# A change to a kernel

A Trainium2 kernel in raw Bass. Each change is traced through the code before it is run; then its result is given, and at the end why.

## The inputs

From the reference program:

~~~python
kernel_name = 'mk_seq_postln_d1_jaxref_r8_a663a2'
~~~

The reference program's inputs, by name, type and shape:

~~~text
L0_attn_x: float32 [1, 2048, 256]
L0_attn_Wq: float32 [256, 256]
L0_attn_Wkv_down: float32 [256, 64]
L0_attn_Wk_up: float32 [64, 256]
L0_attn_Wv_up: float32 [64, 256]
L0_ffn_gate_w: float32 [16, 256]
L0_ffn_w1: float32 [16, 176, 256]
L0_ffn_w2: float32 [16, 256, 176]
L0_ffn_w3: float32 [16, 176, 256]
L0_ffn_sw1: float32 [352, 256]
L0_ffn_sw2: float32 [256, 352]
L0_ffn_sw3: float32 [352, 256]
~~~

## The kernel

This version passes the check below. Parts that the changes do not touch are left out, as marked.

~~~python
from contextlib import ExitStack
from itertools import product
import numpy as np
import concourse.bass as bass
from concourse import mybir
F32 = mybir.dt.float32
F32R = mybir.dt.float32r
BF16 = mybir.dt.bfloat16
I32 = mybir.dt.int32
U32 = mybir.dt.uint32
ALU = mybir.AluOpType
ACT = mybir.ActivationFunctionType
AX = mybir.AxisListType
P = 128
HEADS, DH, LATENT = 16, 16, 64
NOPE = DH // 4
ROPE_D = DH - NOPE
THETA = 10000.0
EPS = 1e-5
CH = 512
TPC = CH // P
GH = 4
UNITS_PER_CHUNK = HEADS // GH
SPLIT = 3 * DH
STACK = 2 * SPLIT
ROWS = STACK + 2
NEG = -3.0e38
PARTS = ((0, 0), (0, 1), (1, 0))
BANKS_A_STEP = (5.44, 4.48, 3.88, 3.90)
MAX_AHEAD = 3
JOBS_A_STEP = 1
ROPE_AHEAD = 7
SHARED_BANKS = ((1, 3), (2,))
SCORE_BANKS = 3
TURN_BANKS = 4
LAST_MAX_BANKS = TURN_BANKS - 1
RAW_BUFS = 2
PROB_BUFS = 3
def build_attention(nc, t, x1_dram):
    S, E = t["x"].shape
    NCH = S // CH
    UNITS = NCH * UNITS_PER_CHUNK
    KT = E // P
    SCALE = 1.0 / float(np.sqrt(DH))
# ... lines 45 to 49 left out
    def max_banks(u):
        c = u // UNITS_PER_CHUNK
        return [(u, h, i, kb) for h in range(GH) for i in range(TPC) for kb in range(c)] + \
               [(u, h, n, c) for h in range(GH) for n in range(len(SHARED_BANKS) + 1)]
    def bank_parts(bank):
        u, h, n, kb = bank
        if kb < u // UNITS_PER_CHUNK:
            return [(n, 0, CH, 0)]
        if n == 0:
            return [(i, i * P, P, i * P) for i in range(TPC)]
        starts = np.cumsum([0] + [i * P for i in SHARED_BANKS[n - 1]])
        return [(i, 0, i * P, int(at)) for i, at in zip(SHARED_BANKS[n - 1], starts)]
    def projection_jobs(c):
        return [("latent", c, 0), ("rope", c, 0), ("rope", c, 1), ("rope", c, 2), ("rope", c, 3),
                ("value", c, 0), ("value", c, 1), ("rope", c, 4), ("rope", c, 5), ("rope", c, 6), ("rope", c, 7)]
    NS = len(steps)
    END = NS + 6
# ... lines 67 to 71 left out
    def room(s):
        return int(filled[s + 1]) - int(filled[s])
    at = NS
    for u in reversed(range(UNITS)):
        at = min(at, first_step[u] - MAX_AHEAD)
# ... lines 77 to 83 left out
    at = NS
# ... lines 85 to 94 left out
        after = last_bank_at[u] + 1 if last_bank_at[u] >= 0 else -1
# ... lines 96 to 124 left out
    def quarters(items, n=4):
        return [items[len(items) * k // n:len(items) * (k + 1) // n] for k in range(n)]
# ... lines 127 to 144 left out
    kq_dram = nc.dram_tensor("kq_split", (NCH, 4, 2, 3, DH * GH, CH), F32, kind="Internal").ap()
    with ExitStack() as ctx:
        def sb(name, shape, dt=F32):
            return ctx.enter_context(nc.sbuf_tensor(name, shape, dt))
        def ps(name, shape):
            return ctx.enter_context(nc.psum_tensor(name, shape, F32))
        def sem(name):
            return ctx.enter_context(nc.semaphore(name))
        k_stack = sb("k_stack", [ROWS, HEADS // 2, S], F32R)
# ... lines 154 to 167 left out
        kq_stage = sb("kq_stage", [P, 2, 2, CH], F32R)
# ... lines 169 to 187 left out
        OFF_Q, OFF_D, OFF_K, OFF_V = 0, 1024, 1280, 1792
# ... lines 189 to 197 left out
        kq_stored = [sem("k_stored"), sem("q_stored")]
# ... lines 199 to 218 left out
        kq_ready = sem("kq_ready")
# ... lines 220 to 229 left out
        LAST = GH * first_step[UNITS - 1]
        def score_bank(n):
            k = (n - LAST) % (SCORE_BANKS + LAST_MAX_BANKS)
            if n < LAST or k < SCORE_BANKS:
                return scores[:, (n if n < LAST else LAST + k) % SCORE_BANKS]
            return turn_ps[:, k - SCORE_BANKS]
        def bank_of(turn):
            return turn_ps[:, turn_bank[turn]]
        def wait_read(eng, job):
            if job in by_act:
                eng.wait_ge(act_read, by_act[job])
            else:
                eng.wait_ge(dve_read, by_dve[job])
        def rotate(eng, op, job, link):
            c, n = job[1:]
            k = 8 * c + n
            cols = slice(256 * (n % 2), 256 * (n % 2) + 256)
            if n == 0:
                eng.wait_ge(rope_loaded, 16 * (c + 1))
            eng.wait_ge(act_read, by_act[job])
            if k:
                eng.wait_ge(roped_ready, k)
            link(op.tensor_tensor(by_cos[:], rope_raw[:, k % RAW_BUFS, 0:256], rope[:, 0, cols], ALU.mult))
            link(op.tensor_tensor(by_sin[:], rope_raw[:, k % RAW_BUFS, 256:512], rope[:, 1, cols], ALU.mult))
            if k >= 2:
                eng.wait_ge(kq_ready, k - 1)
            op.tensor_tensor(roped[:, k % 2], by_cos[:], by_sin[:], ALU.add).then_inc(roped_ready, 1)
        @block.sync
        def _(sp):
            sp.dma_start(w_raw[:, OFF_D:OFF_K].rearrange("p (k n) -> p k n", k=KT),
                         t["w_down"].rearrange("(k p) n -> p k n", p=P)).then_inc(w_loaded[0], 16)
            sp.dma_start(x_raw[:], t["xT"][:, 0:CH].rearrange("(k p) n -> p k n", p=P)).then_inc(x_loaded, 16)
            def load_q(u):
                c, g = divmod(u, UNITS_PER_CHUNK)
                m, j0 = g // 2, GH * (g % 2)
                if u == 0:
                    sp.wait_ge(zeros_low, 1)
                if u == 2:
                    sp.wait_ge(zeros_high, 1)
                if u:
                    sp.wait_ge(q_stacked, 16 * 2 * u)
                if u >= 4:
                    sp.wait_ge(pe_scores, GH * first_step[u - 3])
                for par in range(2):
                    src = kq_dram[c, 2 * m + 1, par].rearrange("copy (d j) n -> (copy d) j n", j=GH)
                    sp.dma_start(q_stack[par * SPLIT:(par + 1) * SPLIT, u % 4, par::2, :].bitcast(F32),
                                 src[:, j0 // 2:j0 // 2 + 2, :]).then_inc(q_stacked, 16)
            def load_chunk(c):
                sp.wait_ge(x_ready, c)
                sp.dma_start(x_raw[:], t["xT"][:, c * CH:(c + 1) * CH].rearrange("(k p) n -> p k n", p=P))\
                    .then_inc(x_loaded, 16)
            def load_tables(c):
                sp.wait_ge(roped_ready, 8 * c)
                sp.dma_start(rope[:], t["rope"][:, :, c * CH:(c + 1) * CH]).then_inc(rope_loaded, 16)
            def store_piece(c, n):
                piece = 4 * c + n
                m, is_q = n // 2, n % 2
                sp.wait_ge(kq_ready, 2 * (piece + 1))
                for two in range(2):
                    rows = slice(two * (P // 2), (two + 1) * (P // 2))
                    for copy, part in enumerate((0, 1, 0) if is_q else (0, 0, 1)):
                        sp.dma_start(kq_dram[c, n, two, copy], kq_stage[rows, piece % 2, part].bitcast(F32))\
                          .then_inc(kq_stored[is_q], 16)
                if is_q:
                    sp.wait_ge(kq_stored[0], 16 * 6 * (piece // 2 + 1))
                    if piece > 1:
                        sp.wait_ge(k_stacked, 16 * (piece // 2))
                    sp.dma_start(k_stack[0:STACK, 4 * m:4 * m + 4, c * CH:(c + 1) * CH].bitcast(F32),
                                 kq_dram[c, n - 1].rearrange("two copy (d j) n -> (two copy d) j n", j=GH)).then_inc(k_stacked, 16)
                    sp.wait_ge(kq_stored[1], 16 * 6 * (piece // 2 + 1))
            load_chunk(1)
            for s in range(-1, END):
                for job in aux_at[s]:
                    if job[0] == "rope" and job[2] % 2:
                        store_piece(job[1], job[2] // 2)
                        if job[1] == 0 and job[2] % 4 == 3:
                            load_q(job[2] // 4 * 2)
                            load_q(job[2] // 4 * 2 + 1)
                        if job[2] == 3 and 0 < job[1] < NCH - 1:
                            load_chunk(job[1] + 1)
                        if job[2] == 7 and job[1] + 1 < NCH:
                            load_tables(job[1] + 1)
                for u in range(4, UNITS):
                    if q_load_at[u] == s:
                        load_q(u)
            sp.wait_ge(x1_stored, 16 * NCH)
        @block.gpsimd
        def _(pool):
            chain = [0]
            def link(ins):
                chain[0] += 1
                ins.then_inc(pool_chain, 1)
                pool.wait_ge(pool_chain, chain[0])
            def split(hi, lo, src, done):
                link(nc.gpsimd.tensor_scalar(hi, src, 1.0, 0.0, ALU.mult, ALU.add))
                nc.gpsimd.tensor_tensor(lo, src, hi.bitcast(F32), ALU.subtract).then_inc(done, 1)
            def split_x(c):
                pool.wait_ge(x_loaded, 16 * (c + 1))
                pool.wait_ge(pe_aux, aux_no[("rope", c - 1, 7)])
                split(x_split[:, 0], x_split[:, 1], x_raw[:], x_ready)
                pool.wait_ge(x_ready, c + 1)
            def load_tokens(c):
                pool.dma_start(x_tok[:], t["x"][c * CH:(c + 1) * CH, :].rearrange("(i p) n -> p i n", p=P))\
                    .then_inc(tok_loaded, 16)
            nc.gpsimd.memset(q_stack[0:STACK, 0:2].bitcast(F32), 0.0).then_inc(zeros_low, 1)
            link(nc.gpsimd.memset(k_stack[STACK:ROWS, :, 0:CH].bitcast(F32), 1.0))
            link(nc.gpsimd.memset(ident[:], 0.0))
            link(nc.gpsimd.affine_select(out=ident[:], in_=ident[:], compare_op=ALU.not_equal, fill=1.0, base=0,
                                         pattern=[[-1, P]], channel_multiplier=1))
            nc.gpsimd.tensor_copy(ident_b[:], ident[:]).then_inc(consts_ready, 1)
            for c in range(1, NCH):
                pool.dma_start(k_stack[STACK:ROWS, :, c * CH:(c + 1) * CH].bitcast(F32),
                               k_stack[STACK:ROWS, :, 0:CH].bitcast(F32)).then_inc(ones_ready, 16)
            link(nc.gpsimd.memset(mask_b[:], 0.0))
            nc.gpsimd.affine_select(out=mask_b[:], in_=mask_b[:], compare_op=ALU.is_ge, fill=NEG, base=0,
                                    pattern=[[-1, P]], channel_multiplier=1).then_inc(consts_ready, 1)
            link(nc.gpsimd.memset(power[:], -0.5))
            def split_rope(c, n):
                k = 8 * c + n
                if c:
                    rotate(pool, nc.gpsimd, ("rope", c, n), link)
                pool.wait_ge(roped_ready, k + 1)
                piece = k // 2
                if piece >= 2 and n % 2 == 0:
                    pool.wait_ge(kq_stored[piece % 2], 16 * 6 * (piece // 2))
                cols = slice(256 * (n % 2), 256 * (n % 2) + 256)
                split(kq_stage[:, piece % 2, 0, cols], kq_stage[:, piece % 2, 1, cols], roped[:, k % 2], kq_ready)
            def inverse_deviation(c):
                pool.wait_ge(var_ready, c + 1)
                nc.gpsimd.tensor_tensor(rstd[:], var_eps[:], power[:], ALU.pow).then_inc(rstd_ready, 1)
                pool.wait_ge(x1_ready, c + 1)
                pool.dma_start(x1_dram[c * CH:(c + 1) * CH, :].rearrange("(p i) n -> p i n", p=P), summed[:])\
                    .then_inc(x1_stored, 16)
                if c + 1 < NCH:
                    load_tokens(c + 1)
            def split_jobs(jobs):
                for job in jobs:
                    if job[0] == "rope":
                        split_rope(job[1], job[2])
            def mask(s):
                u, b = steps[s]
                c = u // UNITS_PER_CHUNK
                if b < TPC * c:
                    return
                off = P * (b - TPC * c)
                pool.wait_ge(exp_done, GH * (s + 1))
                v = probs[:, s % PROB_BUFS, :, off:off + P]
                nc.gpsimd.affine_select(out=v, in_=v, compare_op=ALU.is_ge, fill=0.0, base=0,
                                        pattern=[[0, GH], [1, P]], channel_multiplier=-1).then_inc(mask_done, 1)
            split_jobs(aux_at[-1][:len(projection_jobs(0))])
# ... lines 380 to 394 left out
        def _(act):
# ... lines 396 to 405 left out
            def high_of_second_chunk():
                act.wait_ge(x_loaded, 16 * 2)
                act.wait_ge(pe_aux, aux_no[("rope", 0, 7)])
                act.wait_ge(x_ready, 1)
                nc.scalar.activation(x_split[:, 0], x_raw[:], ACT.Copy).then_inc(hi_ready, 1)
            def store_maxima(u):
                wait_read(act, ("maxima", u))
                if u:
                    act.wait_ge(m_stacked, 32 * u)
                for part in range(2):
                    act.dma_start(q_stack[STACK + part:STACK + part + 1, u % 4].rearrange("o h n -> o (h n)").bitcast(F32),
                                  m_rows[:, u % 2, part, :].bitcast(F32)).then_inc(m_stacked, 16)
            def read_aux(job):
                kind, c, n = job
                act.wait_ge(pe_aux, aux_no[job])
                if kind == "rope":
# ... lines 422 to 424 left out
                    nc.scalar.activation(rope_raw[:, k % RAW_BUFS], bank_of(job), ACT.Copy,
                                         scale=SCALE if (n // 2) % 2 else 1.0).then_inc(act_read, 1)
                else:
                    nc.scalar.activation(v_ones[:, TPC * c + 2 * n:TPC * c + 2 * n + 2, :, 0:DH],
                                         bank_of(job).rearrange("p (t h d) -> p t h d", t=2, h=HEADS), ACT.Copy)\
                      .then_inc(act_read, 1)
            def run_jobs(jobs):
                for job in jobs:
                    if job == ("rope", 0, 7):
                        high_of_second_chunk()
                    if job in by_act:
                        read_aux(job)
                    elif job[0] == "maxima":
                        store_maxima(job[1])
            def copy_output(u):
                act.wait_ge(pe_pv, first_step[u + 1])
                if u:
                    act.wait_ge(pe_aux, aux_no[("out", u - 1)])
                nc.scalar.activation(out_t[:], pv_ps[:], ACT.Copy).then_inc(pv_done, 1)
# ... lines 444 to 462 left out
        def _(pe):
            def bank_free(turn):
                before = turn_before[turn]
                if before in max_no:
                    pe.wait_ge(max_done, max_no[before])
                elif before:
                    wait_read(pe, before)
                return bank_of(turn)
            def projection(job):
# ... lines 472 to 484 left out
                elif kind == "rope":
# ... lines 486 to 490 left out
                    if c == 0 and n < 3:
                        pe.wait_ge(w_ready, 3 if n == 2 else 2)
                    aux = bank_free(job)
                    for partner in range(2):
# ... lines 495 to 547 left out
            def max_unit(u):
                c, g = divmod(u, UNITS_PER_CHUNK)
                pe.wait_ge(k_stacked, 16 * (2 * c + g // 2 + 1))
                pe.wait_ge(q_stacked, 16 * 2 * (u + 1))
# ... lines 552 to 590 left out
            def run_banks(banks):
                for bank in banks:
                    if bank[1:] == (0, 0, 0):
                        max_unit(bank[0])
                    max_bank(bank)
            def before_scores():
                for job in aux_at[-1]:
                    if job[0] == "maxima":
                        pe.wait_ge(consts_ready, 2)
                        run_banks(m for m in max_at[-1] if m[0] == job[1])
                    run_aux(job)
                run_banks(m for m in max_at[-1] if last_bank_at[m[0]] >= 0)
# ... lines 603 to 616 left out
        def _(dve):
            chain = [0]
            def link(ins):
                chain[0] += 1
                ins.then_inc(dve_chain, 1)
                dve.wait_ge(dve_chain, chain[0])
# ... lines 623 to 650 left out
            def fold_maxima(u):
                c = u // UNITS_PER_CHUNK
                dve.wait_ge(max_done, max_no[max_banks(u)[-1]])
                if u >= 2:
                    dve.wait_ge(pe_aux, aux_no[("maxima", u - 2)])
                nc.vector.tensor_reduce(mx_row[:, u % 2, :], mx[:, u % 2, :, 0:c + 2], AX.X, ALU.max)\
                  .then_inc(mx_ready, 1)
# ... lines 658 to 680 left out
            def normalise(job):
                u = job[1]
                c, g = divmod(u, UNITS_PER_CHUNK)
                v = bank_of(job).rearrange("p (i h d) -> p i h d", i=TPC, h=GH)
                if u:
                    dve.wait_ge(dve_read, by_dve[("out", u - 1)])
                link(nc.vector.reciprocal(recip[:], v[:, :, :, DH]))
                a = attn[:, :, g * GH * DH:(g + 1) * GH * DH].rearrange("p i (h d) -> p i h d", h=GH)
                nc.vector.tensor_tensor(a, v[:, :, :, 0:DH],
                                        recip[:].unsqueeze(3).to_broadcast([P, TPC, GH, DH]), ALU.mult)\
                  .then_inc(dve_read, 1)
            def variance(c):
# ... lines 693 to 703 left out
                link(last)
                nc.vector.tensor_scalar(var_eps[:], mean_var[:, :, 1], EPS, None, ALU.add).then_inc(var_ready, 1)
            def layer_norm(c):
                dve.wait_ge(rstd_ready, c + 1)
                for i in range(TPC):
                    last = nc.vector.tensor_scalar(summed[:, i, :], summed[:, i, :], mean_var[:, i, 0:1],
                                                   rstd[:, i:i + 1], ALU.subtract, ALU.mult)
                last.then_inc(x1_ready, 1)
# ... lines 712 to 744 left out
INTER = 176
EXPERTS = 16
TOP_K = 2
HALF = INTER // 2
RANKS_AT = 4
RING = 4
def build_experts(nc, t, x1_dram, out):
    S, E = out.shape
    TT = S // P
    KT = E // P
    SLOTS = (S * TOP_K + EXPERTS * (P - 1)) // P
    SHARED = 2 * TT
    ITEMS = SHARED + SLOTS
    TOKEN, BEST, WEIGHTS, ROW = E, E + 1, E + 2, E + 4
    slot_x = nc.dram_tensor("slot_x", (SLOTS * P, ROW), F32, kind="Internal").ap()
    token_y = nc.dram_tensor("token_y", (TOP_K * S + RING * P, E), F32, kind="Internal").ap()
    with ExitStack() as ctx:
        def sb(name, shape, dt=F32):
            return ctx.enter_context(nc.sbuf_tensor(name, shape, dt))
        def ps(name, shape):
            return ctx.enter_context(nc.psum_tensor(name, shape, F32))
        def sem(name):
            return ctx.enter_context(nc.semaphore(name))
# ... lines 768 to 771 left out
        x1 = sb("x1_sb", [P, TT, ROW])
        x1_t = sb("x1_t", [P, 2, KT, S], F32R)
        base = sb("base", [P, TT, E])
        ys = sb("ys", [P, RING, E])
        logits_t = base[0:EXPERTS, 0:S // E, :].rearrange("p i n -> p (i n)")
        up_raw = base[:, S // E:, :].rearrange("p i n -> p (i n)")[:, 0:4 * KT * INTER]\
            .rearrange("p (h k n) -> p h k n", h=2, k=KT)
        dn_raw = ys[0:HALF].rearrange("p (h k) n -> p h k n", h=2)
# ... lines 780 to 789 left out
        row = sb("row", [P, 4, TT])
        best = sb("best", [P, TOP_K, TT])
        best_f = sb("best_f", [P, 2, TT])
        chosen = sb("chosen", [P, 2, TT, EXPERTS])
# ... lines 794 to 799 left out
        expert = sb("expert", [P, 48], I32)
        place = sb("place", [P, TT, EXPERTS])
        place_of = sb("place_of", [P, TT, EXPERTS])
        slot_f = sb("slot_f", [P, 2, TT])
        slot = sb("slot", [P, 2, TT], I32)
        xg = sb("xg", [P, RING, ROW])
        xg_t = sb("xg_t", [P, 2, KT, P])
        silu = sb("silu", [P, 2, INTER])
        hidden = sb("hidden", [P, 2, INTER])
        hidden_t = sb("hidden_t", [HALF, 2, 2, P])
        part_w = sb("part_w", [P, RING, 2])
        weight = sb("weight", [P, RING])
        second = sb("second", [P, RING])
        dest = sb("dest", [P, RING], I32)
        hidden_split = sb("hidden_split", [HALF, 2, 2, 2, P], F32R)
        yg = x1_t[:, 0].bitcast(F32).rearrange("p b (k i e) -> p b k i e", k=TOP_K, i=TPC)
        stats = sb("stats2", [P, TT, 6])
        mean_var = sb("mean_var2", [P, TT, 2])
        var_eps = sb("var_eps2", [P, TT])
        rstd = sb("rstd2", [P, TT])
        neg_mean = sb("neg_mean", [P, TT])
        shift = sb("shift", [P, TT])
        xt_ps = ps("xt_ps", [P, 2, 512])
        gu_ps = ps("gu_ps", [P, 2, 512])
        ht_ps = ps("ht_ps", [P, 2, 512])
        y_ps = ps("y_ps", [P, 2, 512])
        small_loaded = sem("small_loaded")
        x1_loaded = [sem(f"x1_loaded{b}") for b in range(TT // TPC)]
        shared_loaded = sem("shared_loaded")
        experts_loaded = sem("experts_loaded")
        zeros_ready = sem("zeros_ready")
# ... lines 831 to 844 left out
        slots_ready = sem("slots_ready")
        experts_ready = sem("experts_ready")
        scattered = sem("scattered")
        chain_sem = sem("dve_chain2")
        xg_loaded = [sem(f"xg_loaded{r}") for r in range(RING)]
        ys_stored = [sem(f"ys_stored{r}") for r in range(RING)]
        pe_xt = sem("pe_xt")
        xt_copied = sem("xt_copied")
        pe_gu = sem("pe_gu")
        silu_done = sem("silu_done")
        hidden_done = sem("hidden_done")
        pe_ht = sem("pe_ht")
        ht_copied = sem("ht_copied")
        pe_y = sem("pe_y")
        y_taken = sem("y_taken")
        results_loaded = [[sem(f"results_loaded{r}_{k}") for k in range(TOP_K)] for r in range(2)]
        route_step = sem("route_step")
        routed = sem("routed")
        store_begun = sem("store_begun")
        shift2_ready = sem("shift2_ready")
        sums_ready = sem("sums_ready")
        var2_ready = sem("var2_ready")
        rstd2_ready = sem("rstd2_ready")
        rows_ready = sem("rows_ready")
        rows_stored = sem("rows_stored")
        iota_e = consts[:, 0:16]
        step_128 = consts[:, 16:32]
        earlier = consts[:, 32:288].rearrange("p (e f) -> p e f", e=EXPERTS)
        iota_slot = consts[:, 288:336]
        token_no = consts[:, 336:336 + TT]
        spare_row = consts[:, 336 + TT:]
        def logit_bank(b):
            return (gu_ps, y_ps)[b // 2][0:EXPERTS, b % 2]
        def loads_of(j, j0):
            return (j - j0) * (16 // RING) + 16 * (j0 // RING + 1)
        LEAD = RING + 2
        UNROLL = 2 * RING
        TURNS = (SLOTS - 1 - LEAD) // UNROLL
        LOOP_END = LEAD + UNROLL * TURNS
        block = ctx.enter_context(nc.Block())
        def over_slots(eng, body, end):
            for j in range(LEAD):
                body(j, j % RING, j)
            with eng.Fori(0, TURNS) as turn:
                for k in range(UNROLL):
                    body(turn * UNROLL + (LEAD + k), (LEAD + k) % RING, LEAD + k)
            for j in range(LOOP_END, end):
                body(j, j % RING, j)
        def load_results(eng, k):
            for r in range(RING):
                eng.wait_ge(ys_stored[r], 16 * ((SLOTS - 1 - r) // RING + 1))
            for b in range(TT // TPC):
                if b >= 2:
                    eng.wait_ge(sums_ready, 2 * (b - 1))
                    eng.wait_ge(results_loaded[b % 2][k], 16 * (b // 2))
                eng.dma_start(yg[:, b % 2, k], token_y[k * S + b * CH:k * S + (b + 1) * CH]
                              .rearrange("(p i) n -> p i n", p=P)).then_inc(results_loaded[b % 2][k], 16)
        @block.sync
        def _(sp):
            for b in range(TT // TPC):
                sp.dma_start(x1[:, b * TPC:(b + 1) * TPC, 0:E],
                             x1_dram[b * CH:(b + 1) * CH].rearrange("(p i) n -> p i n", p=P)).then_inc(x1_loaded[b], 16)
            sp.dma_start(gate_raw[:], t["gate"]).then_inc(small_loaded, 16)
            sp.dma_start(consts[:], t["consts"]).then_inc(small_loaded, 16)
            sp.dma_start(up_raw, t["w_up"][:, EXPERTS:]).then_inc(shared_loaded, 16)
            sp.dma_start(dn_raw, t["w_dn"][:, EXPERTS:]).then_inc(shared_loaded, 16)
            sp.wait_ge(zeros_ready, 3)
            for j in range(0, SLOTS, RING):
                n = min(RING, SLOTS - j)
                sp.dma_start(slot_x[j * P:(j + n) * P].rearrange("(i p) n -> p i n", p=P),
                             blank[:, 0:n]).then_inc(slots_cleared, 16)
            for e in range(0, EXPERTS, 4):
                sp.dma_start(w_up[:, e:e + 4], t["w_up"][:, e:e + 4]).then_inc(experts_loaded, 16)
                sp.dma_start(w_dn[:, e:e + 4], t["w_dn"][:, e:e + 4]).then_inc(experts_loaded, 16)
            sp.wait_ge(scattered, 16 * TOP_K * TT)
            def load(j, r, j0):
                if j0 >= RING:
                    sp.wait_ge(pe_xt, j + (1 - RING))
                    sp.wait_ge(routed, 2 * j + 2 * (1 - RING))
                sp.dma_start(xg[:, r, :], slot_x[bass.ds(j * P, P), :]).then_inc(xg_loaded[r], 16)
            over_slots(sp, load, SLOTS)
            load_results(sp, 0)
            for b in range(TT // TPC):
                sp.wait_ge(rows_ready, b + 1)
                sp.dma_start(out[b * CH:(b + 1) * CH].rearrange("(i p) n -> p i n", p=P),
                             base[:, b * TPC:(b + 1) * TPC]).then_inc(rows_stored, 16)
            sp.wait_ge(rows_stored, 16 * (TT // TPC))
        @block.gpsimd
        def _(pool):
            nc.gpsimd.memset(ident[:], 0.0).then_inc(consts2_ready, 1)
            nc.gpsimd.memset(ones_b[:], 1.0).then_inc(consts2_ready, 1)
            nc.gpsimd.memset(power[:], -0.5).then_inc(consts2_ready, 1)
            nc.gpsimd.memset(member[:, TT, :], 0.0).then_inc(consts2_ready, 1)
            nc.gpsimd.memset(blank[:], 0.0).then_inc(zeros_ready, 1)
            pool.wait_ge(zeros_ready, 1)
            nc.gpsimd.memset(blank[:, :, BEST:BEST + 1], -1.0).then_inc(zeros_ready, 1)
            pool.wait_ge(consts2_ready, 4)
            nc.gpsimd.affine_select(out=ident[:], in_=ident[:], compare_op=ALU.not_equal, fill=1.0, base=0,
                                    pattern=[[-1, P]], channel_multiplier=1).then_inc(consts2_ready, 1)
            nc.gpsimd.affine_select(out=before_b[:], in_=ones_b[:], compare_op=ALU.is_gt, fill=0.0, base=0,
                                    pattern=[[1, P]], channel_multiplier=-1).then_inc(consts2_ready, 1)
            pool.wait_ge(small_loaded, 32)
            nc.gpsimd.tensor_copy(blank[:, :, TOKEN], spare_row).then_inc(zeros_ready, 1)
            pool.wait_ge(slots_ready, 1)
            pool.wait_ge(slots_cleared, 16 * ((SLOTS + RING - 1) // RING))
            for b in range(TT // TPC):
                pool.wait_ge(x1_loaded[b], 16)
            for i in range(TT):
                for k in range(TOP_K):
                    pool.indirect_dma_start(out=slot_x, out_offset=bass.IndirectOffsetOnAxis(ap=slot[:, k, i:i + 1], axis=0),
                                            in_=x1[:, i, :], in_offset=None).then_inc(scattered, 16)
            def store(j, r, j0):
                pool.wait_ge(y_taken, j + (TT + 1))
                pool.wait_ge(routed, 2 * j + 2)
                pool.sem_inc(store_begun)
                pool.indirect_dma_start(out=token_y, out_offset=bass.IndirectOffsetOnAxis(ap=dest[:, r:r + 1], axis=0),
                                        in_=ys[:, r, :], in_offset=None).then_inc(ys_stored[r], 16)
            over_slots(pool, store, SLOTS)
            for b in range(TT // TPC):
                at = slice(b * TPC, (b + 1) * TPC)
                pool.wait_ge(var2_ready, 2 * (b + 1))
                nc.gpsimd.tensor_tensor(rstd[:, at], var_eps[:, at], power[:], ALU.pow).then_inc(rstd2_ready, 1)
                pool.wait_ge(rstd2_ready, b + 1)
                nc.gpsimd.tensor_tensor(shift[:, at], neg_mean[:, at], rstd[:, at], ALU.mult).then_inc(shift2_ready, 1)
        @block.scalar
        def _(act):
            def high_part(split, raw):
                nc.scalar.activation(split[:, 0], raw, ACT.Copy).then_inc(weights_high, 1)
            for p in range(TT // 2):
                act.wait_ge(pe_x1t, p + 1)
                nc.scalar.activation(x1_t[:, 0, :, 2 * p * P:2 * (p + 1) * P].rearrange("p k (i n) -> p k i n", i=2),
                                     xt_ps[:, p % 2].rearrange("p (i k n) -> p k i n", i=2, k=KT), ACT.Copy)\
                  .then_inc(x1t_high, 1)
                if p == 3:
                    act.wait_ge(small_loaded, 32)
                    high_part(gate, gate_raw[:])
            act.wait_ge(shared_loaded, 32)
            high_part(shared_up, up_raw)
            high_part(shared_dn, dn_raw)
            for b in (1, 3):
                act.wait_ge(pe_logits, b + 1)
                nc.scalar.activation(logits_t[:, b * CH:(b + 1) * CH], logit_bank(b), ACT.Copy).then_inc(logits_copied[1], 1)
            act.wait_ge(shift_ready, 1)
            nc.scalar.activation(probs[:], shifted[:], ACT.Exp).then_inc(exps_ready, 1)
            def gate_of(n, par, n0):
                act.wait_ge(pe_gu, n + 1)
                if n0 >= 2:
                    act.wait_ge(hidden_done, n - 1)
                nc.scalar.activation(silu[:, par], gu_ps[:, par, 0:INTER], ACT.Silu).then_inc(silu_done, 1)
            def hidden_high(n):
                act.wait_ge(pe_ht, n + 1)
                if n >= 2:
                    act.wait_ge(pe_y, n - 1)
                nc.scalar.activation(hidden_split[:, n % 2, 0], ht_ps[0:HALF, n % 2, 0:2 * P].rearrange("p (k n) -> p k n", k=2),
                                     ACT.Copy).then_inc(ht_high, 1)
            for n in range(SHARED):
                gate_of(n, n % 2, n)
                if n:
                    hidden_high(n - 1)
            def slot_tile(j, r, j0):
                act.wait_ge(pe_xt, j + 1)
                if j0 >= 2:
                    act.wait_ge(pe_gu, j + (SHARED - 1))
                nc.scalar.activation(xg_t[:, j0 % 2], xt_ps[:, j0 % 2, 0:E].rearrange("p (k n) -> p k n", k=KT), ACT.Copy)\
                  .then_inc(xt_copied, 1)
                if j0:
                    gate_of(j + (SHARED - 1), (j0 + 1) % 2, SHARED)
                else:
                    hidden_high(SHARED - 1)
            over_slots(act, slot_tile, SLOTS)
            gate_of(ITEMS - 1, (ITEMS - 1) % 2, SHARED)
            load_results(act, 1)
            for b in range(TT // TPC):
                act.wait_ge(shift2_ready, b + 1)
                for i in range(b * TPC, (b + 1) * TPC):
                    last = nc.scalar.activation(base[:, i, :], base[:, i, :], ACT.Identity, bias=shift[:, i:i + 1],
                                                scale=rstd[:, i:i + 1])
                last.then_inc(rows_ready, 1)
        @block.tensor
        def _(pe):
            pe.wait_ge(consts2_ready, 6)
            for p in range(TT // 2):
                if p % 2 == 0:
                    pe.wait_ge(x1_loaded[p // 2], 16)
                if p >= 2:
                    pe.wait_ge(x1t_low, p - 1)
                for i in range(2):
# ... lines 1032 to 1037 left out
            for b in range(TT // TPC):
                for n, (k, (a, g)) in enumerate(product(range(KT), PARTS)):
                    last = nc.tensor.matmul(logit_bank(b), gate[:, g, k, :], x1_t[:, a, k, b * CH:(b + 1) * CH],
                                            start=(n == 0), stop=(n == 3 * KT - 1))
                last.then_inc(pe_logits, 1)
# ... lines 1043 to 1049 left out
            def ranks():
                pe.wait_ge(members_ready, 1)
                r = xt_ps[:, 1, 0:(TT + 1) * EXPERTS].rearrange("p (i e) -> p i e", e=EXPERTS)
                nc.tensor.matmul(r, before_b[:], member[:], start=True, stop=False)
                for i in range(TT):
                    last = nc.tensor.matmul(r[:, i + 1:, :], ones_b[:],
                                            member[:, i:i + 1, :].to_broadcast([P, TT - i, EXPERTS]),
                                            start=False, stop=(i == TT - 1))
                last.then_inc(pe_ranks, 1)
            def up(n, par, n0, x_of, e):
                if n0 >= 2:
                    pe.wait_ge(hidden_done, n - 1)
                for k in range(KT):
                    last = nc.tensor.matmul(gu_ps[:, par, 0:2 * INTER], x_of(k), w_up[:, e, k, :],
                                            start=(k == 0), stop=(k == KT - 1))
                last.then_inc(pe_gu, 1)
            def up_shared(n):
                i, half = divmod(n, 2)
                if n >= 2:
                    pe.wait_ge(hidden_done, n - 1)
                for m, (k, (a, b)) in enumerate(product(range(KT), PARTS)):
                    last = nc.tensor.matmul(gu_ps[:, n % 2, 0:2 * INTER], x1_t[:, a, k, i * P:(i + 1) * P],
                                            shared_up[:, b, half, k, :], start=(m == 0), stop=(m == 3 * KT - 1))
                last.then_inc(pe_gu, 1)
            def turn_hidden(n, par, n0):
                pe.wait_ge(hidden_done, n + 1)
                if n0 >= 2:
                    pe.wait_ge(ht_copied, n - 1)
                for k in range(2):
                    last = nc.tensor.transpose(ht_ps[0:HALF, par, k * P:(k + 1) * P],
                                               hidden[:, par, k * HALF:(k + 1) * HALF], ident[:])
                last.then_inc(pe_ht, 1)
            def down(n, par, bank, group, e):
                pe.wait_ge(ht_copied, n + 1)
                pe.wait_ge(y_taken, group)
                for k in range(2):
                    last = nc.tensor.matmul(y_ps[:, bank, 0:E], hidden_t[:, par, k, :], w_dn[:, e, k, :],
                                            start=(k == 0), stop=(k == 1))
                last.then_inc(pe_y, 1)
            def down_shared(n):
                i, half = divmod(n, 2)
                pe.wait_ge(ht_copied, n + 1)
                if half == 0 and i >= 2:
                    pe.wait_ge(y_taken, i - 1)
                for m, (k, (a, b)) in enumerate(product(range(2), PARTS)):
                    last = nc.tensor.matmul(y_ps[:, i % 2, 0:E], hidden_split[:, n % 2, a, k, :], shared_dn[:, b, half, k, :],
                                            start=(half == 0 and m == 0), stop=(half == 1 and m == 5))
                last.then_inc(pe_y, 1)
# ... lines 1098 to 1106 left out
            def turn_rows(j, r, par, j0):
                pe.wait_ge(xg_loaded[r], loads_of(j, j0))
                if j0 >= 2:
                    pe.wait_ge(xt_copied, j - 1)
                for k in range(KT):
                    last = nc.tensor.transpose(xt_ps[:, par, k * P:(k + 1) * P], xg[:, r, k * P:(k + 1) * P], ident[:])
                last.then_inc(pe_xt, 1)
            def expert_of(j):
                return pe.value_load(expert[0:1, bass.ds(j, 1)], min_val=0, max_val=EXPERTS - 1)
# ... lines 1116 to 1137 left out
        def _(dve):
            chain = [0]
            def link(ins):
                chain[0] += 1
                ins.then_inc(chain_sem, 1)
                dve.wait_ge(chain_sem, chain[0])
            def low_part(split, raw, n):
                dve.wait_ge(weights_high, n)
                nc.vector.tensor_tensor(split[:, 1], raw, split[:, 0].bitcast(F32), ALU.subtract).then_inc(weights_low, 1)
# ... lines 1147 to 1159 left out
            def along_e(v):
                return v.unsqueeze(2).to_broadcast([P, TT, EXPERTS])
            def softmax():
                dve.wait_ge(pe_logits, TT // TPC + 1)
                dve.wait_ge(small_loaded, 32)
                logits = xt_ps[:, 0, 0:TT * EXPERTS].rearrange("p (i e) -> p i e", e=EXPERTS)
                link(nc.vector.tensor_reduce(row[:, 0, :], logits, AX.X, ALU.max))
                nc.vector.tensor_tensor(shifted[:], logits, along_e(row[:, 0, :]), ALU.subtract).then_inc(shift_ready, 1)
            def scale_probs():
                dve.wait_ge(exps_ready, 1)
                link(nc.vector.tensor_reduce(row[:, 1, :], probs[:], AX.X, ALU.add))
                link(nc.vector.reciprocal(row[:, 2, :], row[:, 1, :]))
                link(nc.vector.tensor_tensor(shifted[:], probs[:], along_e(row[:, 2, :]), ALU.mult))
            def along_t(v):
                return v.unsqueeze(1).to_broadcast([P, TT, EXPERTS])
            def pick(k, of):
                link(nc.vector.tensor_reduce(best[:, k, :], of, AX.X, ALU.max))
                link(nc.vector.tensor_tensor(place_of[:], of, along_e(best[:, k, :]), ALU.not_equal))
                link(nc.vector.scalar_tensor_tensor(out=place[:], in0=place_of[:], scalar=float(EXPERTS), in1=along_t(iota_e),
                                                    op0=ALU.mult, op1=ALU.add))
                link(nc.vector.tensor_reduce(best_f[:, k, :], place[:], AX.X, ALU.min))
                link(nc.vector.tensor_tensor(chosen[:, k], along_t(iota_e), along_e(best_f[:, k, :]), ALU.is_equal))
            def first_choice():
                pick(0, shifted[:])
                link(nc.vector.scalar_tensor_tensor(out=probs[:], in0=chosen[:, 0], scalar=-2.0, in1=shifted[:],
                                                    op0=ALU.mult, op1=ALU.add))
            def second_choice():
                pick(1, probs[:])
                dve.wait_ge(consts2_ready, 6)
                nc.vector.tensor_tensor(member[:, 0:TT, :], chosen[:, 0], chosen[:, 1], ALU.add).then_inc(members_ready, 1)
            def slots_of():
                dve.wait_ge(pe_ranks, 1)
                r = xt_ps[:, 1, 0:(TT + 1) * EXPERTS].rearrange("p (i e) -> p i e", e=EXPERTS)
                link(nc.vector.tensor_copy(count[:], r[:, TT, :]))
                link(nc.vector.tensor_tensor(grid[:], count[:].unsqueeze(2).to_broadcast([P, EXPERTS, TT]),
                                             step_128.unsqueeze(1).to_broadcast([P, EXPERTS, TT]), ALU.is_gt))
                link(nc.vector.tensor_reduce(tiles[:, 0, :], grid[:], AX.X, ALU.add))
                link(nc.vector.tensor_tensor(grid[:], tiles[:, 0:1, :].to_broadcast([P, EXPERTS, EXPERTS]), earlier, ALU.mult))
                link(nc.vector.tensor_reduce(tiles[:, 1, :], grid[:], AX.X, ALU.add))
                link(nc.vector.tensor_scalar(count[:], tiles[:, 1, :], float(P), None, ALU.mult))
                link(nc.vector.tensor_tensor(place[:], r[:, 0:TT, :], count[:].unsqueeze(1).to_broadcast([P, TT, EXPERTS]), ALU.add))
                for k in range(TOP_K):
                    link(nc.vector.tensor_tensor(place_of[:], place[:], chosen[:, k], ALU.mult))
                    link(nc.vector.tensor_reduce(slot_f[:, k, :], place_of[:], AX.X, ALU.add))
                link(nc.vector.tensor_copy(x1[:, :, TOKEN], token_no))
                link(nc.vector.tensor_copy(x1[:, :, BEST], best_f[:, 0, :]))
                link(nc.vector.tensor_copy(x1[:, :, WEIGHTS:ROW].rearrange("p i k -> p k i"), best[:]))
                nc.vector.tensor_copy(slot[:], slot_f[:]).then_inc(slots_ready, 1)
            def experts_of():
                link(nc.vector.tensor_tensor(tiles[:, 2, :], tiles[:, 0, :], tiles[:, 1, :], ALU.add))
                link(nc.vector.tensor_tensor(grid2[:], tiles[:, 2:3, :].to_broadcast([P, 48, EXPERTS]),
                                             iota_slot.unsqueeze(2).to_broadcast([P, 48, EXPERTS]), ALU.is_le))
                link(nc.vector.tensor_reduce(expert_f[:], grid2[:], AX.X, ALU.add))
                nc.vector.tensor_scalar(expert[:], expert_f[:], float(EXPERTS - 1), None, ALU.min).then_inc(experts_ready, 1)
            def hide(n, par, n0):
                dve.wait_ge(silu_done, n + 1)
                if n0 >= 2:
                    dve.wait_ge(pe_ht, n - 1)
                nc.vector.tensor_tensor(hidden[:, par], silu[:, par], gu_ps[:, par, INTER:2 * INTER], ALU.mult)\
                  .then_inc(hidden_done, 1)
            def copy_hidden(n, par, n0):
                dve.wait_ge(pe_ht, n + 1)
                if n0 >= 2:
                    dve.wait_ge(pe_y, n - 1)
                nc.vector.tensor_copy(hidden_t[:, par], ht_ps[0:HALF, par, 0:2 * P].rearrange("p (k n) -> p k n", k=2))\
                  .then_inc(ht_copied, 1)
            def split_hidden(n):
                dve.wait_ge(ht_high, n + 1)
                nc.vector.tensor_tensor(hidden_split[:, n % 2, 1], ht_ps[0:HALF, n % 2, 0:2 * P].rearrange("p (k n) -> p k n", k=2),
                                        hidden_split[:, n % 2, 0].bitcast(F32), ALU.subtract).then_inc(ht_copied, 1)
            def take_shared(i):
                dve.wait_ge(pe_y, 2 * i + 2)
                nc.vector.tensor_tensor(base[:, i, :], x1[:, i, 0:E], y_ps[:, i % 2, 0:E], ALU.add).then_inc(y_taken, 1)
            stages = {1: scale_probs, 2: first_choice, 3: second_choice,
                      RANKS_AT + 1: slots_of, RANKS_AT + 2: experts_of}
# ... lines 1235 to 1245 left out
            def route(j, r, j0):
# ... lines 1247 to 1256 left out
                dve.wait_ge(route_step, 3 * j + 3)
                nc.vector.tensor_tensor(weight[:, r:r + 1], part_w[:, r, 0:1], part_w[:, r, 1:2], ALU.add).then_inc(routed, 1)
                nc.vector.tensor_tensor(dest[:, r:r + 1], second[:, r:r + 1], xg[:, r, TOKEN:TOKEN + 1], ALU.add)\
                  .then_inc(routed, 1)
            def take(j, r, j0):
                dve.wait_ge(pe_y, j + (SHARED + 1))
                dve.wait_ge(routed, 2 * j + 2)
                nc.vector.tensor_scalar(ys[:, r, :], y_ps[:, (TT + j0) % 2, 0:E], weight[:, r:r + 1], None, ALU.mult)\
                  .then_inc(y_taken, 1)
            def slot_tile(j, r, j0):
                route(j, r, j0)
                hide(j + SHARED, j0 % 2, SHARED)
                if j0:
                    copy_hidden(j + (SHARED - 1), (j0 + 1) % 2, SHARED)
                else:
                    split_hidden(SHARED - 1)
                if j0 < 2:
                    if j0 == 1:
                        take_shared(TT - 1)
                else:
                    take(j - 2, (r + 2) % RING, j0 - 2)
            over_slots(dve, slot_tile, SLOTS)
            copy_hidden(ITEMS - 1, (ITEMS - 1) % 2, SHARED)
            for j in range(SLOTS - 2, SLOTS):
                take(j, j % RING, j)
            for b in range(TT // TPC):
                at = slice(b * TPC, (b + 1) * TPC)
                for k in range(TOP_K):
                    dve.wait_ge(results_loaded[b % 2][k], 16 * (b // 2 + 1))
                    nc.vector.tensor_tensor(base[:, at, :], base[:, at, :], yg[:, b % 2, k], ALU.add).then_inc(sums_ready, 1)
                    dve.wait_ge(sums_ready, 2 * b + k + 1)
                for i in range(b * TPC, (b + 1) * TPC):
                    last = nc.vector.bn_stats(stats[:, i, :], base[:, i, :])
                link(last)
                for i in range(b * TPC, (b + 1) * TPC):
                    last = nc.vector.bn_aggr(mean_var[:, i, :], stats[:, i, :])
                link(last)
                nc.vector.tensor_scalar(var_eps[:, at], mean_var[:, at, 1], EPS, None, ALU.add).then_inc(var2_ready, 1)
                nc.vector.tensor_scalar(neg_mean[:, at], mean_var[:, at, 0], -1.0, None, ALU.mult).then_inc(var2_ready, 1)
def build_program(nc, t, out):
    x1_dram = nc.dram_tensor("x1_rows", out.shape, F32, kind="Internal").ap()
    build_attention(nc, t, x1_dram)
    build_experts(nc, t, x1_dram, out)
def layout(inputs):
    a = {k.removeprefix("L0_"): np.asarray(v) for k, v in inputs.items()}
    x = a["attn_x"][0]
    S = x.shape[0]
    even, odd = list(range(NOPE, DH, 2)), list(range(NOPE + 1, DH, 2))
    own = list(range(NOPE)) + even + odd
    partner = list(range(NOPE)) + odd + even
    cols = [(m + 2 * j + two) * DH + d for order in (own, partner) for m in (0, 8) for two in range(2)
            for d in order for j in range(GH)]
    freqs = np.float32(1.0) / np.float32(THETA) ** (np.arange(0, ROPE_D, 2, dtype=np.float32) / np.float32(ROPE_D))
# ... lines 1310 to 1318 left out
    up = np.concatenate([np.concatenate([w1, s1]), np.concatenate([w3, s3])], axis=1).transpose(0, 2, 1)
# ... lines 1320 to 1339 left out
def kernel(**inputs):
    from concourse import bacc
    from concourse.bass_utils import run_bass_kernel_spmd
    arrays = layout(inputs)
    S, E = arrays["x"].shape
    nc = bacc.Bacc("TRN2", target_bir_lowering=False, num_devices=1)
    t = {name: nc.dram_tensor(name, a.shape, mybir.dt.from_np(a.dtype), kind="ExternalInput").ap()
         for name, a in arrays.items()}
    out = nc.dram_tensor("out", (S, E), F32, kind="ExternalOutput").ap()
    build_program(nc, t, out)
    got = run_bass_kernel_spmd(nc, [arrays], core_ids=[0]).results[0]["out"]
    return got.reshape(1, S, E)
~~~

## The check

Each version is built for the chip and then run in the instruction-level simulator with its race detector on. The run must end, and the outputs must be finite and agree with the reference within bounds. A version can fail by a data race, a semaphore race, a deadlock, NaN or inf, wrong values, a read of memory that it has not written, or a refusal by the build. The simulator fills memory that was never written with NaN and refuses most reads of bytes that still belong to an earlier tile.

## Change 1, to the kernel above

~~~diff
--- before.py
+++ after.py
@@ -288,7 +288,7 @@
                 for two in range(2):
                     rows = slice(two * (P // 2), (two + 1) * (P // 2))
                     for copy, part in enumerate((0, 1, 0) if is_q else (0, 0, 1)):
-                        sp.dma_start(kq_dram[c, n, two, copy], kq_stage[rows, piece % 2, part].bitcast(F32))\
+                        sp.dma_start(k_stack[0:16, 0:4, 0:CH].bitcast(F32), kq_stage[rows, piece % 2, part].bitcast(F32))\
                           .then_inc(kq_stored[is_q], 16)
                 if is_q:
                     sp.wait_ge(kq_stored[0], 16 * 6 * (piece // 2 + 1))
~~~

### Trace

1. The single hunk is in `store_piece` on the sync queue. The destination of each of the six stores per piece changes from `kq_dram[c, n, two, copy]` (DRAM) to `k_stack[0:16, 0:4, 0:CH].bitcast(F32)` (SBUF). The source `kq_stage[rows, piece % 2, part]`, the semaphore `kq_stored[is_q]` and its increment of 16 stay.

2. Shapes. `kq_dram` has shape (NCH, 4, 2, 3, DH*GH, CH), so `kq_dram[c, n, two, copy]` is [64, 512], or 32768 elements. The source has rows of 64 partitions and 512 columns, also [64, 512]. The new destination is [16, 4, 512], also 32768 elements. Element counts match and shapes differ. Does the builder refuse this? The passing code already pairs different shapes: `q_stack[par * SPLIT:(par + 1) * SPLIT, u % 4, par::2, :]` is [48, 2, 512] against a source [(copy d), j, n] of the same shape, and the load of `k_stack[0:STACK, 4 * m:4 * m + 4, ...]` is [96, 4, 512] against a source `"(two copy d) j n"` written with three grouped names, where "two copy d" is 2*3*16 = 96. Those pairs match exactly. A mismatch of [64, 512] with [16, 4, 512] is a case the printed lines do not settle: `m_rows[:, u % 2, part, :]` into `"o (h n)"` has an omitted first shape. Whether `dma_start` demands equal shapes or only equal element counts is not stated by the Trainium skill.

3. Legality of the destination itself: dim 0 covers partitions 0..15, later dims step inside the row, with 4 heads times S and 512 columns. That keeps to the partition rule. `k_stack` is F32R [98, 8, S], bitcast to F32, and the source is bitcast to F32 as well, so no cast is made and HWDGE is allowed.

4. Ordering among the six stores. For piece 0, c = 0, n = 0: `sp.wait_ge(kq_ready, 2 * (piece + 1))` waits for 2, then six DMAs are issued with no wait between them. Before the change each had its own (two, copy) region. Now all six write the same bytes, partitions 0..15, indices 0..3 of the second dim, columns 0..511. The Trainium skill's DMA page states that two DMAs through one engine or queue are not ordered, and only the completion semaphore orders them. The first wait on `kq_stored` in the sync program comes in piece 1: `sp.wait_ge(kq_stored[0], 16 * 6 * (piece // 2 + 1))`, after all twelve stores. So the second store of piece 0 writes over the first while it may be in flight. This is write against write in SBUF with nothing between.

5. Do the values differ? `copy, part` over (0, 0, 1) gives high, high, low parts, and two gives different rows, so the conflicting writes carry different data. This happens at the first piece, before anything reads the destination.

6. The load that follows in piece 1: `kq_dram[c, n - 1]` is read into `k_stack[0:STACK, ...]`. With the stores moved, which instruction writes `kq_dram`? No printed line remains; the only store printed is the changed one. The declaration is `kind="Internal"`, so these bytes are never written. The read comes after `kq_stored[0]` reaches 96, and thus after the overlapping stores of piece 0 have been issued. `load_q(0)` reads `kq_dram[0, 1, par]`, likewise unwritten. Those reads would be of memory that the kernel has not written, which the check names as a failure.

7. The same load writes `k_stack[0:96, 0:4, 0:512]` for m = 0, while piece 1's six stores (`kq_stored[1]`, waited only afterwards to 96) write `k_stack[0:16, 0:4, 0:512]`. That is a second unordered pair. For later chunks, piece 4 on writes those bytes while PE matmuls of earlier units may read `k_stack`, a further race.

8. Semaphore counts: six increments of 16 per piece still meet `16 * 6 * (piece // 2 + 1)`, and `split_rope` waits on the same totals. No deadlock arises. Whether several DMAs sharing one semaphore matter is unchanged, since the waits take the full total.

9. Ranking. The overlapping stores of piece 0 come first in program order, unordered on every schedule. The unwritten DRAM read in piece 1 is also certain, but is issued after stores that overlap, once the first six have completed. A race detector would meet the write pair first, when the second store is issued. The build refusal over shape remains possible but rests on unseen builder behaviour. The forecast is a data race on `k_stack[0:16, 0:4, 0:512]` between the stores of piece 0, with the unwritten read of `kq_dram` second.

Verdict before the run: it fails with a data race (chance of passing: 2 in 100).

### Result

The version failed with a data race.

~~~text
RaceCondition: Single-core race (core 0)
WRITE(k_stack) without proper synchronization with prior op WRITE(k_stack) that updates k_stored to 16, but this WRITE only waited on k_stored >= 0. Both are SDMA packets (numbered per (queue, engine) ring, over the whole run, in the order their producers registered them): prior is packets on HWDGE queue of SP (qSPDynamicHW) engines 0,1,2,3,4,5,6,7,8,9,10,11,12,13,14,15 (#3 on engine 0); current is packets on HWDGE queue of SP (qSPDynamicHW) engines 0,1,2,3,4,5,6,7,8,9,10,11,12,13,14,15 (#4 on engine 0): same ring (engine 0), but no packet from #3 up to (not including) #4 carries DMB or WB, an [cut]
Prior Instruction I-57 :  SP DMACopy wait:S[kq_ready]>=2 out=[dt.float32@k_stack_set:[[16384, 16], [2048, 4], [1, 512]]] in=[dt.float32@kq_stage_set:[[2048, 64], [1, 1], [1, 512]]] queue=qSPDynamicHW mode=Copy oob_is_err=True cce_op=AluOpType.bypass single_packet=False ant_dge_precooked=False  update:S[k_stored]+=16
Current Instruction I-58 :  SP DMACopy out=[dt.float32@k_stack_set:[[16384, 16], [2048, 4], [1, 512]]] in=[dt.float32@kq_stage_set:[[2048, 64], [1, 1], [1, 512]]] queue=qSPDynamicHW mode=Copy oob_is_err=True cce_op=AluOpType.bypass single_packet=False ant_dge_precooked=False  update:S[k_stored]+=16
~~~

## Trying a fix

Step 4 found it: I-57 and I-58 are consecutive k stores, the current one waiting on k_stored >= 0, one destination. Steps 6 and 7 also need mending: k needs its own k_stack rows and no reload; q must return to kq_dram. The message is cut.

~~~diff
--- before.py
+++ after.py
@@ -289,12 +289,13 @@
                     rows = slice(two * (P // 2), (two + 1) * (P // 2))
                     for copy, part in enumerate((0, 1, 0) if is_q else (0, 0, 1)):
-                        sp.dma_start(k_stack[0:16, 0:4, 0:CH].bitcast(F32), kq_stage[rows, piece % 2, part].bitcast(F32))\
+                        low = two * SPLIT + copy * DH
+                        to = kq_dram[c, n, two, copy] if is_q else \
+                            k_stack[low:low + DH, 4 * m:4 * m + 4, c * CH:(c + 1) * CH].bitcast(F32)
+                        sp.dma_start(to, kq_stage[rows, piece % 2, part].bitcast(F32))\
                           .then_inc(kq_stored[is_q], 16)
                 if is_q:
                     sp.wait_ge(kq_stored[0], 16 * 6 * (piece // 2 + 1))
-                    if piece > 1:
-                        sp.wait_ge(k_stacked, 16 * (piece // 2))
-                    sp.dma_start(k_stack[0:STACK, 4 * m:4 * m + 4, c * CH:(c + 1) * CH].bitcast(F32),
-                                 kq_dram[c, n - 1].rearrange("two copy (d j) n -> (two copy d) j n", j=GH)).then_inc(k_stacked, 16)
+                    for _ in range(16):
+                        sp.sem_inc(k_stacked)
                     sp.wait_ge(kq_stored[1], 16 * 6 * (piece // 2 + 1))
             load_chunk(1)
~~~

Each k store now owns 16 rows, four heads and one chunk; the 64 source rows are already ordered as (d j). The sync queue waits for all six k stores, then adds 16 to `k_stacked`, so `max_unit` keeps its count. The risks are the unequal shapes in a copy between SBUF tensors, and `sem_inc` on the sync queue, printed only for Pool. Neither looks grave. Chance of passing: 77 in 100.

The patched version passed the check.

The patched version passed, though not on a chip. It cures the fault: k stores get disjoint `k_stack` regions, and q stores again get disjoint `kq_dram` regions. The run also bears out the unequal shapes and `sem_inc` on the sync queue. It gives up the direct store for q, since `load_q` still reads `kq_dram`. The k half of `kq_dram` now has no printed use. No part of the patch was tested alone.

## Why change 1 failed

The rule that decides the case comes from the Trainium skill's page on DMA: neither one queue nor one engine orders the writes of two DMAs; the completion semaphore does. Before the change, the index `[c, n, two, copy]` protected this wait-free loop, since it gave each store its own region.

A chip would be harmed (not run). The reported two carry the same source data, but the third store carries the low part and other stores other rows. As far as the printed lines show, `kq_dram` would also be read without this kernel having written it.

The trace in hindsight. The forecast was right, and step 4 decided it.

Step 5 is false for the reported pair: "the conflicting writes carry different data". For `is_q` = 0 the parts are (0, 0, 1), so the first two stores, with `two` = 0, read the same rows of part 0. The third store is the first that differs.

Step 2's examples do not bear out its words "The passing code already pairs different shapes": the two pairs that it gives have equal shapes, as its own "Those pairs match exactly" says.

The result settles step 2's doubt: the build accepted a [64, 512] source into a [16, 4, 512] destination. The patched version keeps such a pair for the k stores, and its outputs agreed with the reference.

Step 6's second fault, `kq_dram` with no printed writer, was not reported by the failing run. The patched version does not have it: the k reload is gone and the q half has its writer back. Step 7's further overlaps were not reported either, and the patch removes them too. The finding of the reported race rested on no left-out lines. Step 6's missing writer assumes that the left-out lines do not write `kq_dram`, and step 7's matmul reads of `k_stack` stand in lines that are left out.

To carry over. When a DMA destination inside a loop loses its loop indices, check whether successive trips now write the same bytes with no completion wait between them, and whether the old destination still has a writer before its readers.
